# A change to a kernel

A Trainium2 kernel in raw Bass. Each change is traced through the code before it is run; then its result is given, and at the end why.

## The inputs

The reference program's inputs, by name, type and shape:

~~~text
x: float32 [2, 1024, 256]
ctx_1024: float32 [2, 77, 256]
mask_BxS2_bf1: bool [2, 77]
mask_Bx1x1xS2_ik0: int32 [2, 1, 1, 77]
L0_attn_Wq: float32 [256, 256]
L0_attn_Wk: float32 [256, 256]
L0_attn_Wv: float32 [256, 256]
L0_attn_Wo: float32 [256, 256]
L0_attn_W_down_kv: float32 [256, 64]
L0_attn_W_up_k: float32 [64, 256]
L0_attn_W_up_v: float32 [64, 256]
L0_xattn_Wq: float32 [256, 256]
L0_xattn_bq: float32 [256]
L0_xattn_Wk: float32 [256, 256]
L0_xattn_bk: float32 [256]
L0_xattn_Wv: float32 [256, 256]
L0_xattn_bv: float32 [256]
L0_xattn_Wo: float32 [256, 256]
L0_xattn_bo: float32 [256]
L0_ffn_w1: float32 [1024, 256]
L0_ffn_b1: float32 [1024]
L0_ffn_w2: float32 [256, 1024]
L0_ffn_b2: float32 [256]
L1_attn_Wq: float32 [256, 256]
L1_attn_bq: float32 [256]
L1_attn_Wk: float32 [256, 256]
L1_attn_bk: float32 [256]
L1_attn_Wv: float32 [256, 256]
L1_attn_bv: float32 [256]
L1_attn_Wo: float32 [256, 256]
L1_attn_bo: float32 [256]
L1_attn_random_matrix: float32 [16, 64]
L1_xattn_Wq: float32 [256, 256]
L1_xattn_bq: float32 [256]
L1_xattn_Wk: float32 [256, 256]
L1_xattn_bk: float32 [256]
L1_xattn_Wv: float32 [256, 256]
L1_xattn_bv: float32 [256]
L1_xattn_Wo: float32 [256, 256]
L1_xattn_bo: float32 [256]
L1_ffn_Wg: float32 [256, 8]
L1_ffn_bg: float32 [8]
L1_ffn_W1: float32 [8, 256, 1024]
L1_ffn_b1: float32 [8, 1024]
L1_ffn_W2: float32 [8, 1024, 256]
L1_ffn_b2: float32 [8, 256]
~~~

## The kernel

This version passes the check below. Parts that the changes do not touch are left out, as marked.

~~~python
from contextlib import ExitStack
import numpy as np
import concourse.bass as bass
from concourse import mybir
F32 = mybir.dt.float32
BF16 = mybir.dt.bfloat16
U32 = mybir.dt.uint32
I32 = mybir.dt.int32
ALU = mybir.AluOpType
ACT = mybir.ActivationFunctionType
AX = mybir.AxisListType.X
P = 128
B, S, D, H = 2, 1024, 256, 16
HD = D // H
T = B * S
KD = D // P
HP = P // HD
NT = T // P
TPG = 4
NG = NT // TPG
# ... lines 21 to 24 left out
F = 1024
FT = F // P
M = 64
E = 8
SLOT_TILES = 2 * NT + E - 1
SLOT = D + 2
IOTA = 40
LN_EPS = 1e-5
CLAMP = 10000.0
DECAY = 0.01 * 0.01
ROUND = 1.5 * 2.0 ** 23
def wait(eng, sem, value):
    if isinstance(value, int) and value <= 0:
        return
    eng.wait_ge(sem, value)
class Steps:
    def __init__(self, eng, sem, start=0):
        self.eng, self.sem, self.n = eng, sem, start
    def did(self, ins):
        ins.then_inc(self.sem, 1)
        self.n += 1
    def wait(self):
        self.eng.wait_ge(self.sem, self.n)
class Core:
    def __init__(self, nc):
        self.nc, self.block = nc, 0
        self.sems, self.zeroed = [], []
    def sb(self, ctx, name, shape, dt=F32):
        return ctx.enter_context(self.nc.sbuf_tensor(f"{name}_sb", list(shape), dt))
    def sem(self, name):
        self.sems.append(self.nc.alloc_semaphore(name=f"b{self.block}_{name}"))
        return self.sems[-1]
    def next_block(self):
        for s in self.zeroed:
            self.nc.release_semaphore(s)
        for s in self.sems:
            self.nc.gpsimd.sem_clear(s)
        self.sems, self.zeroed = [], self.sems
        self.block += 1
# ... lines 64 to 66 left out
    def start(self, eng):
        if not self.started:
            for dst, src in self.copies:
                eng.dma_start(dst, src).then_inc(self.done, 16)
        self.started = True
    def wait(self, eng):
        eng.wait_ge(self.done, 16 * len(self.copies))
# ... lines 74 to 87 left out
        def _(sp):
            for g in range(NG):
                b, q = divmod(g * TPG, QT)
                sp.dma_start(k.x[:, g * TPG:(g + 1) * TPG, :],
                             d["x"][b, q * P:(q + TPG) * P, :].rearrange("(t p) n -> p t n", p=P)).then_inc(x_in[g], 16)
            sp.dma_start(k.ident[:, :], d["c_ident"]).then_inc(small_in, 16)
            sp.dma_start(k.hmask[:, :], d["c_hmask"]).then_inc(small_in, 16)
            sp.wait_ge(small_in, 2 * 16)
        @block.vector
        def _(dve):
            for t in range(NT):
                if t % TPG == 0:
                    dve.wait_ge(x_in[t // TPG], 16)
                dve.bn_stats(k.stats[:, t, :], k.x[:, t, :])
    k.stats_known = True
def normalise(k, loads, keep=None):
# ... lines 104 to 106 left out
    xn_ready, turned, xt_done, loaded = k.sem("xn_ready"), k.sem("turned"), k.sem("xt_done"), k.sem("loaded")
    with ExitStack() as c, nc.Block() as block:
        sid = k.block
        mv = k.sb(c, f"mv{sid}", [P, NT, 2])
        var = k.sb(c, f"var{sid}", [P, NT])
        std = k.sb(c, f"std{sid}", [P, NT])
        std2 = k.sb(c, f"std2{sid}", [P, NT])
        rstd = k.sb(c, f"rstd{sid}", [P, NT])
# ... lines 115 to 119 left out
        def _(sp):
            for dst, src in loads:
                sp.dma_start(dst, src).then_inc(loaded, 16)
            wait(sp, loaded, 16 * len(loads))
# ... lines 124 to 152 left out
        def _(act):
            act.wait_ge(var_ready, 1)
            act.activation(std[:, :], var[:, :], ACT.Sqrt).then_inc(std_ready, 1)
            for g in range(NG):
                act.wait_ge(turned, g + 1)
                for kd in range(KD):
                    act.activation(k.xt[:, kd, g * G:(g + 1) * G], k.ps[:, 2 * (g % 2) + kd, :],
                                   ACT.Copy).then_inc(xt_done, 1)
        @block.tensor
        def _(pe):
            for g in range(NG):
                wait(pe, xt_done, KD * (g - 1))
                for j in range(TPG):
                    pe.wait_ge(xn_ready, g * TPG + j + 1)
                    for kd in range(KD):
                        last = pe.transpose(k.ps[:, 2 * (g % 2) + kd, j * P:(j + 1) * P],
                                            xn(g * TPG + j)[:, kd * P:(kd + 1) * P], k.ident[:, :])
                last.then_inc(turned, 1)
# ... lines 171 to 181 left out
        def _(sp):
            if bias is not None:
                sp.dma_start(bb[:, :], bias.partition_broadcast(P)).then_inc(bias_in, 16)
        @block.gpsimd
        def _(pool):
            if bias is not None:
                pool.wait_ge(bias_in, 16)
                for t in range(NT):
                    pool.tensor_tensor(k.x[:, t, :], k.x[:, t, :], bb[:, :], ALU.add).then_inc(biased, 1)
# ... lines 191 to 213 left out
        def _(act):
            for g in range(NG):
                act.wait_ge(turned, g + 1)
                wait(act, out_ready, (g - 1) * TPG)
                for kd in range(KD):
                    act.activation(at[:, kd, g % 2, :], k.ps[:, 2 * (g % 2) + kd, :], ACT.Copy).then_inc(at_done, 1)
        @block.vector
        def _(dve):
            for t in range(NT):
                if bias is not None:
                    dve.wait_ge(biased, t + 1)
                dve.wait_ge(out_ready, t + 1)
                dve.tensor_tensor(k.x[:, t, :], k.x[:, t, :], k.ps[:, 4 + t % TPG, 0:D], ALU.add).then_inc(added, 1)
                if t > 0:
                    dve.wait_ge(added, t)
                    dve.bn_stats(k.stats[:, t - 1, :], k.x[:, t - 1, :])
            dve.wait_ge(added, NT)
            dve.bn_stats(k.stats[:, NT - 1, :], k.x[:, NT - 1, :])
        k.stats_known = True
def latent_projections(k, v_heads, fade_in, stacks, later):
# ... lines 234 to 241 left out
    SLOTS = 6
    stored = [k.sem(f"stored{s}") for s in range(SLOTS)]
    fade_arrived = k.sem("fade_arrived")
    scale = 1.0 / 16.0
# ... lines 246 to 249 left out
    with ExitStack() as c, nc.Block() as block:
# ... lines 251 to 310 left out
        def _(dve):
            own = Steps(dve, bound_own)
            dve.tensor_tensor(wsum[:, :, :], k.w["wk_t"][:, :, :], k.w["wv_t"][:, :, :], ALU.add).then_inc(wsum_ready, 1)
            def apply_fade(e):
# ... lines 315 to 321 left out
                dve.tensor_tensor_reduce(out=rest[:, e % 4, :], in0=k.ps[:, n % 4, :], in1=fade[:, side, half * G:(half + 1) * G],
                                         scale=sign * (scale if is_query(e) else 1.0), scalar=-3.0e38, op0=ALU.mult, op1=ALU.max,
                                         accum_out=extremes[:, version, n:n + 1]).then_inc(faded, 1)
# ... lines 325 to 353 left out
        def _(pool):
            for e in range(NV):
                pool.wait_ge(part2_done, e + 1)
                pool.wait_ge(rest1_done, e + 1)
                pool.tensor_tensor(parts[:, e % SLOTS, 2, :], rest[:, e % 4, :], parts[:, e % SLOTS, 1, :],
                                   ALU.subtract).then_inc(part3_done, 1)
# ... lines 360 to 390 left out
        def _(sp):
# ... lines 392 to 412 left out
            later.wait(sp)
# ... lines 414 to 417 left out
    n, half = divmod(g, 2)
# ... lines 419 to 429 left out
def stacks_arrived(eng, stacks, g):
    eng.wait_ge(stacks.arrived[g % 3], 16 * sum(6 if x % 2 else 12 for x in range(g % 3, g + 1, 3)))
def latent_attention(k, v_heads, attn, decay, inner, stacks):
# ... lines 433 to 437 left out
    summed, mix_copied, mix_turned, inverted, weighted = (
        k.sem("summed"), k.sem("mix_copied"), k.sem("mix_turned"), k.sem("inverted"), k.sem("weighted"))
    constants, v_staged, split_own, clip_own, zeros_set = (
        k.sem("constants"), k.sem("v_staged"), k.sem("split_own"), k.sem("clip_own"), k.sem("zeros_set"))
    GROUPS = 2 * B * H // HEADS
    TILES = HEADS * TPG
# ... lines 444 to 479 left out
    with ExitStack() as c, nc.Block() as block:
        vh = k.sb(c, "v_head", [P, 2, HEADS, QT, VW])
        junk = k.sb(c, "faded_scores", [P, 2, S])
        peak = k.sb(c, "peak", [P, 2, TILES])
# ... lines 484 to 516 left out
        def _(pe):
# ... lines 518 to 555 left out
            def sum_values(s):
# ... lines 557 to 571 left out
                last.then_inc(summed, 1)
# ... lines 573 to 586 left out
            pe.wait_ge(constants, 1)
# ... lines 588 to 610 left out
        def _(pool):
# ... lines 612 to 614 left out
            pool.tensor_copy(ident_b[:, :], k.ident[:, :]).then_inc(constants, 1)
            pool.wait_ge(constants, 1)
            own.did(pool.memset(vh[:, :, :, :, HD:HD + 1], 1.0))
            def stage_values(n):
                b, first = divmod(n * HEADS, H)
                wait(pool, summed, (n - 1) * 2 * QT)
                pool.tensor_copy(vh[:, n % 2, :, :, 0:HD], v_heads[:, b * H + first:b * H + first + HEADS, :, :]).then_inc(v_staged, 1)
            def split_peaks(g):
# ... lines 623 to 632 left out
                pool.tensor_tensor(parts[2], peak_rest[:, :, :], parts[1], ALU.subtract).then_inc(peaks_split, 1)
                pool.wait_ge(peaks_split, g + 1)
            def select(g, i):
                s = g * QT + i
                lo = block_of(g, i) * P
                later = probs_of(s)[:, :, lo:lo + P]
# ... lines 639 to 657 left out
        def _(dve):
            def weight(g):
# ... lines 660 to 663 left out
                dve.reciprocal(inv[:, g % 2, :, :], o[:, :, :, HD]).then_inc(inverted, 1)
# ... lines 665 to 672 left out
            def highest(tile):
                g, x = divmod(tile, TILES)
                dve.wait_ge(scored, tile + 1)
                wait(dve, peaks_split, g - 1)
                wait(dve, peaked, tile - 1)
                dve.nop(nofuse=True)
                dve.tensor_tensor_reduce(out=junk[:, tile % 2, :], in0=tile_scores(tile), in1=inner[:, window(tile)],
                                         scale=1.0, scalar=-3.0e38, op0=ALU.mult, op1=ALU.max,
                                         accum_out=peak[:, g % 2, x:x + 1]).then_inc(peaked, 1)
# ... lines 682 to 697 left out
            def clipped_path():
                own = Steps(dve, clip_own)
                def clipped_highest(tile):
# ... lines 701 to 712 left out
                    dve.tensor_reduce(peak[:, g % 2, x:x + 1], junk[:, 0, :], AX, ALU.max).then_inc(peaked, 1)
# ... lines 714 to 756 left out
        def _(act):
            def exponential(g, i, h):
# ... lines 759 to 761 left out
                if h == 0:
                    wait(act, summed, s - 2)
                if h < HEADS:
                    out = probs_of(s)[:, h, :]
                else:
                    wait(act, summed, s - 3)
# ... lines 768 to 774 left out
            def copy_mix(g):
                act.wait_ge(summed, (g + 1) * QT)
# ... lines 777 to 792 left out
def context_operands(k, c, d, layer, mask, fill, fill_value):
# ... lines 794 to 796 left out
    o.tiles = [k.sb(c, f"ctx{sid}", [P, KD, B * C]), k.sb(c, f"bq{sid}", [P, KD]), k.sb(c, f"bk{sid}", [P, KD]),
               k.sb(c, f"bv{sid}", [C, D]), k.sb(c, f"mask{sid}", [P, B * C], mask.dtype), k.sb(c, f"fill{sid}", [P, P]),
               k.sb(c, f"keymask{sid}", [C, B], mask.dtype)]
    sources = [d["c_ctx_t"].rearrange("(k p) n -> p k n", p=P), d[f"L{layer}_xattn_bq"], d[f"L{layer}_xattn_bk"],
               d[f"L{layer}_xattn_bv"].partition_broadcast(C), mask.partition_broadcast(P), fill,
# ... lines 802 to 808 stand in the diff
    kv_ready, operands_done = k.sem("kv_ready"), k.sem("operands_done")
    q_ready, q_done = k.sem("q_ready"), k.sem("q_done")
    scored, peaked, peaks_split, peaks_turned, peaks_copied = (
        k.sem("scored"), k.sem("peaked"), k.sem("peaks_split"), k.sem("peaks_turned"), k.sem("peaks_copied"))
# ... lines 813 to 818 stand in the diff
    UNITS = NG * SLOTS
    VW = 32
    PARTS = 3
# ... lines 822 to 827 stand in the diff
        ctx_sb, bq_sb, bk_sb, bv_sb, mask_sb, fill_sb, keymask_sb = operands.tiles
        hidden = k.sb(c, f"hidden{sid}", [P, B * C])
# ... lines 830 to 841 left out
        peak = k.sb(c, f"peak{sid}", [P, TPG, RG, SLOTS])
        peak_rest = k.sb(c, f"peakrest{sid}", [P, RG, SLOTS])
        peak_parts = k.sb(c, f"peakparts{sid}", [P, 2, TPG, RG, 32], BF16)
        peak_t = k.sb(c, f"peakt{sid}", [P, T], BF16)
# ... lines 846 to 851 stand in the diff
        def set_of(t, half):
            i = 2 * t + half
            return [2, 0, 1][i % 3] if i < FIRST else 2
# ... lines 855 to 859 left out
        def _(pe):
# ... lines 861 to 869 left out
            def project(n):
# ... lines 871 to 874 left out
                for kd in range(KD):
                    last = pe.matmul(k.ps[:, q_bank(n), :], wq[:, kd, m * P:(m + 1) * P],
                                     k.xt[:, kd, g * G:(g + 1) * G], start=kd == 0, stop=kd == KD - 1)
                last.then_inc(q_ready, 1)
            def scores(t, half):
# ... lines 880 to 885 stand in the diff
                for kd in range(KD):
                    for r in range(2 * half, 2 * half + 2):
                        rows = slice(32 * r, 32 * r + 32)
                        last = pe.matmul(k.ps[:, 2 * set_of(t, half) + r % 2, kd * PAIR * C:(kd + 1) * PAIR * C],
# ... lines 890 to 958 left out
            for n in range(1, UNITS):
# ... lines 960 to 966 left out
                    turn_mix(n - SLOTS - 1)
                if n + AHEAD < NT:
                    scores(n + AHEAD, 1)
                if n % SLOTS == 2 and n + 2 < UNITS:
                    turn_peaks(n // SLOTS + 1)
            mix_values(UNITS - 1)
            for t in range(UNITS - SLOTS - 1, NT):
                turn_mix(t)
        @block.gpsimd
        def _(pool):
            own = Steps(pool, split_own)
            pool.memset(peak_parts[:, :, :, :, :], 0.0).then_inc(parts_zeroed, 1)
            pool.wait_ge(parts_zeroed, 1)
            for t in range(NT):
# ... lines 981 to 984 left out
                own.did(pool.tensor_copy(parts[0], peak[:, j, :, :]))
                own.wait()
                own.did(pool.tensor_tensor(peak_rest[:, :, :], peak[:, j, :, :], parts[0], ALU.subtract))
                own.wait()
                own.did(pool.tensor_copy(parts[1], peak_rest[:, :, :]))
# ... lines 990 to 998 stand in the diff
            own.did(dve.tensor_reduce(pick[:, :], k.ident[:, :].rearrange("p (r a n) -> p n r a", r=RG, n=SLOTS)[:, :, :, 0:PARTS],
                                      mybir.AxisListType.XY, ALU.add))
            own.did(dve.tensor_copy(ident_b[:, :], k.ident[:, :]))
# ... lines 1002 to 1023 left out
            def highest(t, half):
                n = 2 * t + half
                dve.wait_ge(scored, n + 1)
# ... lines 1027 to 1032 stand in the diff
            def weight(t):
                dve.wait_ge(mix_turned, t + 1)
                o = k.ps[:, turn_bank(t), :].rearrange("p (h d) -> p h d", d=VW)
                dve.reciprocal(inv[:, t % 2, :], o[:, :, HD]).then_inc(inverted, 1)
                dve.wait_ge(inverted, t + 1)
                dve.tensor_tensor(attn[:, t, 0:D].rearrange("p (h d) -> p h d", d=HD), o[:, :, 0:HD],
                                  inv[:, t % 2, :].unsqueeze(2).to_broadcast([P, H, HD]), ALU.mult).then_inc(weighted, 1)
            for t in range(AHEAD + 1):
                for half in range(2):
                    highest(t, half)
            for n in range(1, UNITS):
                if n + AHEAD < NT:
                    highest(n + AHEAD, 0)
                if n > SLOTS:
# ... lines 1047 to 1052 stand in the diff
        def _(act):
            def copy_q(n):
                g, m = divmod(n, KD)
                act.wait_ge(q_ready, n + 1)
                act.activation(qt[:, m, g * G:(g + 1) * G], k.ps[:, q_bank(n), :], ACT.Identity,
                               bias=bq_sb[:, m:m + 1]).then_inc(q_done, 1)
# ... lines 1059 to 1061 left out
            def exponential(n, half):
# ... lines 1063 to 1066 left out
                act.activation(pt[:, n % 2, 2 * half:2 * half + 2, :], k.ps[0:C, 2 * half:2 * half + 2, :], ACT.Exp,
                               bias=key_fill[:, b:b + 1]).then_inc(exp_done, 1)
# ... lines 1069 to 1079 left out
            for n in range(1, UNITS):
# ... lines 1081 to 1084 left out
                if n % SLOTS == 2 and n + 2 < UNITS:
                    copy_peaks(n // SLOTS + 1)
# ... lines 1087 to 1149 stand in the diff
        scr = k.sb(c, "f_scr", [P, 2, F])
# ... lines 1151 to 1163 stand in the diff
            sp.dma_start(b1b[:, :], b1.partition_broadcast(P)).then_inc(loaded, 16)
            sp.dma_start(b2b[:, :], b2.partition_broadcast(P)).then_inc(loaded, 16)
        def root(own, out, s, v, r, tmp, raw):
            own.did(own.eng.reciprocal(r, raw))
            own.wait()
            own.did(own.eng.tensor_tensor(tmp, v, r, ALU.mult))
# ... lines 1170 to 1176 left out
        def quant_scales(own, peak_, rms_, winv_):
            dve = own.eng
            own.did(dve.tensor_tensor(t1, peak_, rms_, ALU.mult))
            own.wait()
            own.did(dve.tensor_scalar(t1, t1, 1e-5, None, ALU.max))
            own.wait()
            own.did(dve.reciprocal(scl, t1))
# ... lines 1184 to 1273 stand in the diff
                act.activation(xqt[:, t % 2, :, :].rearrange("p k n -> p (k n)"), psb[:, t % 2, 0:KD * P],
                               ACT.Copy).then_inc(xqt_done, 1)
            copy_x(0)
            for t in range(NT):
# ... lines 1278 to 1280 left out
                act.activation(hh[:, t, :], pre[:, t % 2, :], ACT.Gelu).then_inc(gelu_done, 1)
                act.wait_ge(gelu_done, t + 1)
                wait(act, h_squared, t - 1)
# ... lines 1284 to 1294 stand in the diff
                pe.wait_ge(xq_ready, t + 1)
                wait(pe, xqt_done, t - 1)
# ... lines 1297 to 1302 stand in the diff
                wait(pe, pre_ready, t - 1)
                for n in range(NF):
                    for kd in range(KD):
                        last = pe.matmul(k.ps[:, 2 + 2 * (t % 2) + n, :], xqt[:, t % 2, kd, :],
                                         w1q[:, kd, n * 512:(n + 1) * 512], start=kd == 0, stop=kd == KD - 1)
# ... lines 1308 to 1311 left out
            def turn_h(t):
                pe.wait_ge(hq_ready, t + 1)
# ... lines 1314 to 1334 left out
def feature_attention(k, attn, wq, wk, wv, operands):
    nc = k.nc
    k.next_block()
    own_sem, operands_done = k.sem("own"), k.sem("operands_done")
# ... lines 1339 to 1346 left out
    RG = 4
# ... lines 1348 to 1353 left out
    with ExitStack() as c, nc.Block() as block:
# ... lines 1355 to 1474 left out
        def _(act):
            def copy_proj(n):
# ... lines 1477 to 1479 left out
                bias = bk_sb if g < NG else bq_sb
                act.activation(pj[:, g % 2, m, :], k.ps[:, 4 + m, :], ACT.Identity, bias=bias[:, m:m + 1]).then_inc(proj_done, 1)
            def exponential(n):
                act.wait_ge(x_ready, n + 1)
                wait(act, feat_done, n - 2)
                act.activation(low[:, n % 3, :], k.ps[:, 2 * (n % 2):2 * (n % 2) + 2, :].rearrange("p a n -> p (a n)"),
                               ACT.Relu, scale=-1.0).then_inc(negated, 1)
                act.wait_ge(negated, n + 1)
                act.activation(low[:, n % 3, :], low[:, n % 3, :], ACT.Exp, scale=-1.0).then_inc(exp_done, 1)
# ... lines 1489 to 1506 left out
        def _(dve):
            own = Steps(dve, own_sem)
# ... lines 1509 to 1549 left out
            def weight(t):
# ... lines 1551 to 1554 left out
                dve.reciprocal(inv[:, t % 2, :], den[:, t % 2, :]).then_inc(inverted, 1)
# ... lines 1556 to 1574 left out
def route(k, r, xn, scratch, wg, bg, b1, w2, b2):
    nc = k.nc
    k.next_block()
    loaded, weights_in, own_sem, gated, cw_done = (
        k.sem("loaded"), k.sem("weights_in"), k.sem("own"), k.sem("gated"), k.sem("cw_done"))
# ... lines 1580 to 1584 left out
    with ExitStack() as c, nc.Block() as block:
# ... lines 1586 to 1589 left out
        before = k.sb(c, "before", [P, P])
        numbers = k.sb(c, "numbers", [P, NT])
        ones = k.sb(c, "ones", [P, P])
# ... lines 1593 to 1601 left out
        both = k.sb(c, "both", [P, NT, E])
# ... lines 1603 to 1607 left out
        tiles = k.sb(c, "expert_tiles", [P, E])
# ... lines 1609 to 1617 left out
        def _(sp):
            sp.dma_start(wg_sb[:, :, :], wg.rearrange("(k p) n -> p k n", p=P)).then_inc(loaded, 16)
            sp.dma_start(bg_sb[:, :], bg.partition_broadcast(P)).then_inc(loaded, 16)
            sp.dma_start(b2_sb[:, :], b2).then_inc(loaded, 16)
            sp.dma_start(iota[:, :], k.iota_in).then_inc(loaded, 16)
            sp.dma_start(before[:, :], k.before_in).then_inc(loaded, 16)
            sp.dma_start(numbers[:, :], k.numbers_in).then_inc(loaded, 16)
# ... lines 1625 to 1631 left out
        def _(pool):
            pool.memset(ones[:, :], 1.0).then_inc(ones_set, 1)
            pool.wait_ge(k.slots_zeroed, 16)
            pool.wait_ge(placed, 1)
            pool.wait_ge(numbered, 2)
            for n in range(2 * NT):
                choice, t = divmod(n, NT)
                pool.indirect_dma_start(out=scratch.x[:, :], out_offset=bass.IndirectOffsetOnAxis(ap=r.slot[:, choice, t:t + 1], axis=0),
                                        in_=xn[:, t, :], in_offset=None).then_inc(scattered, 16)
            pool.wait_ge(scattered, 2 * NT * 16)
        @block.tensor
        def _(pe):
            pe.wait_ge(loaded, 96)
# ... lines 1645 to 1653 left out
            pe.matmul(k.ps[:, 7, NT * E:2 * NT * E], ones[:, :], hs, start=True, stop=True).then_inc(counted, 1)
# ... lines 1655 to 1664 left out
        def _(act):
            act.wait_ge(exp_ready, 1)
            act.activation(prob[:, :, :].rearrange("p t e -> p (t e)"), logit[:, :, :].rearrange("p t e -> p (t e)"),
                           ACT.Exp).then_inc(exp_done, 1)
            for g in range(NG):
                act.wait_ge(turned, g + 1)
                act.activation(cwt[:, g * TPG:(g + 1) * TPG, :].rearrange("p t n -> p (t n)"), k.ps[0:E, 1 + g, :],
                               ACT.Copy).then_inc(turned_done, 1)
        @block.vector
        def _(dve):
            own = Steps(dve, own_sem)
# ... lines 1676 to 1678 left out
            dve.wait_ge(loaded, 96)
# ... lines 1680 to 1684 left out
            dve.tensor_tensor(logit[:, :, :], logit[:, :, :], wide(m1[:, :]), ALU.subtract).then_inc(exp_ready, 1)
# ... lines 1686 to 1737 left out
def experts(k, r, scratch):
# ... lines 1739 to 1742 left out
    x_turned, x_copied, chosen = k.sem("x_turned"), k.sem("x_copied"), k.sem("chosen")
    pre_ready, h_done = k.sem("pre_ready"), k.sem("h_done")
    y_ready, y_copied, to_taken = k.sem("y_ready"), k.sem("y_copied"), k.sem("to_taken")
    BODY = 2
# ... lines 1747 to 1749 left out
    with ExitStack() as c, nc.Block() as block:
# ... lines 1751 to 1771 left out
        def _(sp):
            def step(i, s):
                n = i * BODY + s
                wait(sp, x_turned, n - 1)
                wait(sp, to_taken, n - 1)
                sp.dma_start(xs[:, s, :], scratch.x[bass.ds(n * P, P), :]).then_inc(x_in[s], 16)
            sp.dma_start(idle[:, :], k.idle_in).then_inc(idle_in, 16)
            bodies(sp, step)
        @block.tensor
        def _(pe):
            def turn_x(i, s):
# ... lines 1783 to 1789 left out
                last.then_inc(x_turned, 1)
# ... lines 1791 to 1803 left out
            def down(i, s):
# ... lines 1805 to 1812 left out
                last.then_inc(y_ready, 1)
# ... lines 1814 to 1824 left out
        def _(pool):
            def step(i, s):
                n = i * BODY + s
                pool.wait_ge(to_taken, n + 1)
                pool.wait_ge(y_copied, n + 1)
                pool.nop(nofuse=True)
                pool.indirect_dma_start(out=scratch.y[:, :], out_offset=bass.IndirectOffsetOnAxis(ap=to[:, s:s + 1], axis=0),
                                        in_=ys[:, s, :], in_offset=None).then_inc(y_out[s], 16)
            bodies(pool, step)
        @block.scalar
        def _(act):
            def copy_x(i, s):
                n = i * BODY + s
                u = s % 2
                act.wait_ge(x_turned, n + 1)
# ... lines 1840 to 1842 left out
            def hidden(i, s):
                n = i * BODY + s
                act.wait_ge(chosen, 2 * n + 2)
                wait(act, y_ready, n - 1)
# ... lines 1847 to 1861 left out
        def _(dve):
            def take_rows(i, s):
                u, later = s % 2, s // BODY
                dve.wait_ge(x_in[u], (i + later + 1) * 16)
                if not (isinstance(i, int) and i + later == 0):
                    dve.wait_ge(y_out[u], (i + later) * 16)
# ... lines 1868 to 1884 left out
            def step(i, s):
# ... lines 1886 to 1890 left out
                dve.wait_ge(y_ready, n + 1)
# ... lines 1892 to 1909 left out
        def _(sp):
            def fetch(n):
                g, choice = divmod(n, 2)
                wait(sp, added, (n - TPG + 1) * TPG)
                first = SLOT_TILES * P + (1 - choice) * T + g * G
                sp.dma_start(rows[:, n % TPG, :, :], scratch.y[first:first + G, :].rearrange("(t p) n -> p t n", p=P)
                             ).then_inc(y_in[n % TPG], 16)
            for n in range(2 * NG):
                fetch(n)
        @block.vector
        def _(dve):
            for n in range(2 * NG):
                g, choice = divmod(n, 2)
                dve.wait_ge(y_in[n % TPG], 16 * (n // TPG + 1))
                wait(dve, added, n * TPG)
                for j in range(TPG):
                    t = g * TPG + j
                    dve.scalar_tensor_tensor(out=k.x[:, t, :], in0=rows[:, n % TPG, j, :], scalar=r.weight[:, choice, t:t + 1],
                                             in1=k.x[:, t, :], op0=ALU.mult, op1=ALU.add).then_inc(added, 1)
        @block.scalar
        def _(act):
            for g in range(NG):
                act.wait_ge(added, 2 * TPG * (g + 1))
                b, q = divmod(g * TPG, QT)
                act.dma_start(out[b, q * P:(q + TPG) * P, :].rearrange("(t p) n -> p t n", p=P),
                              k.x[:, g * TPG:(g + 1) * TPG, :]).then_inc(stored, 16)
            act.wait_ge(stored, NG * 16)
# ... lines 1937 to 1948 left out
def program(nc, d, out):
    with ExitStack() as ctx:
# ... lines 1951 to 1953 left out
        attn = k.sb(ctx, "attn", [P, NT, SLOT])
        k.ident = k.sb(ctx, "ident", [P, P])
        k.hmask = k.sb(ctx, "hmask", [P, HP])
        k.iota_in, k.before_in, k.numbers_in, k.idle_in = d["c_iota"], d["c_before"], d["c_numbers"], d["c_idle"]
        k.ps = ctx.enter_context(nc.psum_tensor("banks", [P, 8, 512], F32))
# ... lines 1959 to 1963 left out
        with ExitStack() as c:
# ... lines 1965 to 1985 left out
            latent_attention(k, v_heads, attn, decay, inner, stacks)
            project_out(k, k.w["L0_attn_Wo"], None, attn)
        with ExitStack() as c:
            w1_raw = k.sb(c, "w1_raw", [P, KD, F])
# ... lines 1990 to 2007 stand in the diff
            normalise(k, loads + more)
            feature_attention(k, attn, w["L1_attn_Wq"], w["L1_attn_Wk"], w["L1_attn_Wv"], operands)
            project_out(k, w["L1_attn_Wo"], d["L1_attn_bo"], attn)
        with ExitStack() as c:
            r = Routing()
            r.w1 = k.sb(c, "experts_w1", [P, E, KD, F])
            r.w1_in = Incoming(nc, "experts_w1_in", [(r.w1[:, e, :, :], d["L1_ffn_W1"][e].rearrange("(k p) n -> p k n", p=P))
                                                     for e in range(E)])
            with ExitStack() as c2:
                w, loads = square_weights(k, c2, d, ["x1q", "x1k", "x1v", "x1o"])
                operands, more = context_operands(k, c2, d, 1, d["c_mask1"], d["c_fill1"], -1e9)
# ... lines 2019 to 2035 left out
def split3(v):
    rows = []
    for _ in range(3):
        m, e = np.frexp(v)
        part = np.trunc(m * 256.0) / 256.0 * 2.0 ** e
# ... lines 2041 to 2087 left out
~~~

## The check

Each version is built for the chip and then run in the instruction-level simulator with its race detector on. The run must end, and the outputs must be finite and agree with the reference within bounds. A version can fail by a data race, a semaphore race, a deadlock, NaN or inf, wrong values, a read of memory that it has not written, or a refusal by the build. The simulator fills memory that was never written with NaN and refuses most reads of bytes that still belong to an earlier tile.

## Change 1, to the kernel above

~~~diff
--- before.py
+++ after.py
@@ -802,7 +802,7 @@
                d[f"c_keymask{layer}"]]
     whole = [o.tiles[0][:, :, :]] + [a[:, :] for a in o.tiles[1:]]
     return o, list(zip(whole, sources))
-def cross_attention(k, attn, wq, wk, wv, operands, later):
+def cross_attention(k, attn, wq, wk, wv, operands, later, ternary=None):
     nc = k.nc
     k.next_block()
     own_sem = k.sem("own")
@@ -813,6 +813,7 @@
     split_own, parts_zeroed = k.sem("split_own"), k.sem("parts_zeroed")
     key_scored, exp_done, mixed, mix_copied = k.sem("key_scored"), k.sem("exp_done"), k.sem("mixed"), k.sem("mix_copied")
     mix_turned, inverted, weighted = k.sem("mix_turned"), k.sem("inverted"), k.sem("weighted")
+    summed, scaled, rounded = k.sem("summed"), k.sem("scaled"), k.sem("rounded")
     RG = 4
     PAIR = 2
     SLOTS = KD * PAIR
@@ -822,6 +823,7 @@
     AHEAD = 6
     FIRST = 10
     TAIL_BANKS = [7, 0, 2, 4]
+    TOTALS = 2 * NT - 5
     scale = 1.0 / 4.0
     with ExitStack() as c, nc.Block() as block:
         sid = k.block
@@ -846,6 +848,11 @@
         pt = k.sb(c, f"pt{sid}", [C, 2, RG, G])
         inv = k.sb(c, f"inv{sid}", [P, 2, H])
         mix = k.sb(c, f"mix{sid}", [P, 2, SLOTS, G])
+        if ternary is not None:
+            ones = k.sb(c, "ones_pp", [P, P])
+            part = k.sb(c, "abs_sums", [P, 2])
+            mean = k.sb(c, "abs_mean", [P, 2])
+            wsc = k.sb(c, "w_scale", [P, 2])
         @block.sync
         def _(sp):
             later.start(sp)
@@ -880,6 +887,9 @@
                 b, g, i = t // QT, t // TPG, 2 * t + half
                 pe.wait_ge(q_done, KD * (g + 1))
                 wait(pe, peaked, i - 2 if i < FIRST else i)
+                if i == TOTALS and ternary is not None:
+                    pe.wait_ge(summed, 3)
+                    pe.matmul(k.ps[:, 2 * set_of(t, half), 510:512], ones[:, :], part[:, :], start=True, stop=True)
                 for r in range(2 * half, 2 * half + 2):
                     pe.matmul(k.ps[:, 2 * set_of(t, half) + r % 2, 0:SLOTS * C], fill_b[32 * r:32 * r + 3, :],
                               hidden4[32 * r:32 * r + 3, b, :, :].rearrange("p s n -> p (s n)"), start=True, stop=True)
@@ -990,9 +1000,21 @@
                 own.wait()
                 pool.tensor_tensor(parts[2], peak_rest[:, :, :], parts[1], ALU.subtract).then_inc(peaks_split, 1)
                 pool.wait_ge(peaks_split, t + 1)
+            if ternary is not None:
+                rounds = Steps(pool, rounded)
+                pool.wait_ge(scaled, 1)
+                for i in range(2):
+                    raw = ternary.raws[i]
+                    rounds.did(pool.tensor_scalar(raw, raw, wsc[:, i:i + 1], ROUND, ALU.mult, ALU.add))
+                    rounds.wait()
+                    rounds.did(pool.tensor_scalar(raw, raw, ROUND + 1.0, ROUND - 1.0, ALU.min, ALU.max))
+                    rounds.wait()
+                    rounds.did(pool.tensor_scalar(ternary.quants[i], raw, -ROUND, 1.0, ALU.add, ALU.mult))
         @block.vector
         def _(dve):
             own = Steps(dve, own_sem)
+            if ternary is not None:
+                dve.memset(ones[:, :], 1.0).then_inc(summed, 1)
             own.did(dve.tensor_scalar(hidden[:, :], mask_sb[:, :], 0.0, None, ALU.is_equal))
             own.did(dve.tensor_scalar(key_fill[:, :], keymask_sb[:, :], 0.0, operands.fill, ALU.is_equal, ALU.mult))
             own.did(dve.tensor_reduce(parity[:, :], k.hmask[:, :].rearrange("p (a j) -> p j a", j=PAIR), AX, ALU.add))
@@ -1027,6 +1049,8 @@
                 if half == 0:
                     wait(dve, peaks_split, t - TPG + 1)
                 bank = 2 * set_of(t, half)
+                if n == TOTALS and ternary is not None:
+                    own.did(dve.tensor_scalar(mean[:, :], k.ps[:, bank, 510:512], 1.0 / (F * D), 1e-5, ALU.mult, ALU.max))
                 dve.tensor_reduce(peak[:, t % TPG, 2 * half:2 * half + 2, :],
                                   k.ps[:, bank:bank + 2, 0:SLOTS * C].rearrange("p r (s n) -> p r s n", n=C),
                                   AX, ALU.max).then_inc(peaked, 1)
@@ -1047,6 +1071,11 @@
                     weight(n - SLOTS - 1)
                 if n + AHEAD < NT:
                     highest(n + AHEAD, 1)
+                if n == 8 and ternary is not None:
+                    own.wait()
+                    dve.reciprocal(wsc[:, :], mean[:, :]).then_inc(scaled, 1)
+                    dve.wait_ge(scaled, 1)
+                    own.did(dve.reciprocal(ternary.winv[:, :], wsc[:, :]))
             for t in range(UNITS - SLOTS - 1, NT):
                 weight(t)
         @block.scalar
@@ -1087,63 +1116,30 @@
                 copy_mix(n - 1)
                 if n == 3:
                     copy_q(KD * 2 + n)
+                if n in (4, 5) and ternary is not None:
+                    i = n - 4
+                    later.wait(act)
+                    act.activation(ternary.quants[i], ternary.raws[i], ACT.Abs, accum_out=part[:, i:i + 1]).then_inc(summed, 1)
             copy_mix(UNITS - 1)
-def quantise_weights(k, raws, quants, winvs):
-    nc = k.nc
-    k.next_block()
-    own_sem, summed, totalled = k.sem("own"), k.sem("summed"), k.sem("totalled")
-    with ExitStack() as c, nc.Block() as block:
-        ones = k.sb(c, "ones_pp", [P, P])
-        tmp = [k.sb(c, f"rawtmp{i}", [P, F * KD]) for i in range(2)]
-        part = k.sb(c, "abs_sums", [P, 2])
-        mean = k.sb(c, "abs_mean", [P, 2])
-        wsc = k.sb(c, "w_scale", [P, 2])
-        @block.sync
-        def _(sp):
-            raws.start(sp)
-        @block.tensor
-        def _(pe):
-            pe.wait_ge(summed, 3)
-            pe.matmul(k.ps[:, 0, 0:2], ones[:, :], part[:, :], start=True, stop=True).then_inc(totalled, 1)
-        @block.scalar
-        def _(act):
-            raws.wait(act)
-            for i in range(2):
-                act.activation(tmp[i][:, :], raws.tiles[i][:, :], ACT.Abs, accum_out=part[:, i:i + 1]).then_inc(summed, 1)
-        @block.vector
-        def _(dve):
-            own = Steps(dve, own_sem)
-            dve.memset(ones[:, :], 1.0).then_inc(summed, 1)
-            raws.wait(dve)
-            dve.wait_ge(totalled, 1)
-            own.did(dve.tensor_scalar(mean[:, :], k.ps[:, 0, 0:2], 1.0 / (F * D), 1e-5, ALU.mult, ALU.max))
-            own.wait()
-            own.did(dve.reciprocal(wsc[:, :], mean[:, :]))
-            own.wait()
-            own.did(dve.reciprocal(winvs[:, :], wsc[:, :]))
-            for i in range(2):
-                own.did(dve.tensor_scalar(tmp[i][:, :], raws.tiles[i][:, :], wsc[:, i:i + 1], ROUND, ALU.mult, ALU.add))
-                own.wait()
-                own.did(dve.tensor_scalar(raws.tiles[i][:, :], tmp[i][:, :], -ROUND, -1.0, ALU.add, ALU.max))
-                own.wait()
-                own.did(dve.tensor_scalar(quants[i], raws.tiles[i][:, :], 1.0, None, ALU.min))
-            own.wait()
+class Ternary:
+    pass
 def ternary_ffn(k, w1q, w2q, winv, b1, b2):
     nc = k.nc
     k.next_block()
-    loaded, own_sem = k.sem("loaded"), k.sem("own")
+    loaded, own_sem, pool_own = k.sem("loaded"), k.sem("own"), k.sem("pool_own")
     var_ready, std_ready = k.sem("var_ready"), k.sem("std_ready")
-    squared, rms_ready = k.sem("squared"), k.sem("rms_ready")
+    squared, rms_ready, scaled = k.sem("squared"), k.sem("rms_ready"), k.sem("scaled")
+    shifts_ready, even_y, odd_y = k.sem("shifts_ready"), k.sem("even_y"), k.sem("odd_y")
     xq_ready, x_turned, xqt_done, up_ready, pre_ready, gelu_done = (
         k.sem("xq_ready"), k.sem("x_turned"), k.sem("xqt_done"), k.sem("up_ready"), k.sem("pre_ready"), k.sem("gelu_done"))
-    h_squared = k.sem("h_squared")
+    h_squared, x_biased, constants = k.sem("h_squared"), k.sem("x_biased"), k.sem("constants")
     hq_ready, h_turned, hqt_done, down_ready, added = (
         k.sem("hq_ready"), k.sem("h_turned"), k.sem("hqt_done"), k.sem("down_ready"), k.sem("added"))
+    even_h, odd_h = k.sem("even_h"), k.sem("odd_h")
     NF = F // 512
-    normalised, x_squared = k.sem("normalised"), k.sem("x_squared")
     with ExitStack() as c, nc.Block() as block:
         mv = k.sb(c, "f_mv", [P, NT, 2])
-        sm = k.sb(c, "f_small", [P, 11, NT])
+        sm = k.sb(c, "f_small", [P, 13, NT])
         b1b = k.sb(c, "f_b1", [P, F])
         b2b = k.sb(c, "f_b2", [P, D])
         y = k.sb(c, "f_y", [P, NT, D])
@@ -1151,13 +1147,14 @@
         xr = k.sb(c, "f_xr", [P, 2, D])
         xq = k.sb(c, "f_xq", [P, 2, D], BF16)
         identb = k.sb(c, "f_identb", [P, P], BF16)
+        rounding = k.sb(c, "f_rounding", [P, 1])
         xqt = k.sb(c, "f_xqt", [P, 2, KD, P], BF16)
         pre = k.sb(c, "f_pre", [P, 2, F])
         hh = k.sb(c, "f_h", [P, NT, F])
         hq = k.sb(c, "f_hq", [P, 2, F], BF16)
         hqt = k.sb(c, "f_hqt", [P, 2, FT, P], BF16)
         var, std, rstd, t1, ss, rms, peak, scl, xinv = (sm[:, i, :] for i in range(9))
-        ss2, peak2 = sm[:, 9, :], sm[:, 10, :]
+        ss2, peak2, shift, steps = (sm[:, i, :] for i in range(9, 13))
         psb = k.ps[:, :, :].rearrange("p a n -> p (a n)").bitcast(BF16).rearrange("p (a n) -> p a n", a=8)
         @block.sync
         def _(sp):
@@ -1184,90 +1181,106 @@
             own.wait()
             own.did(dve.tensor_scalar(scl, scl, 127.0, None, ALU.mult))
             own.wait()
+            dve.tensor_tensor(steps, scl, rms_, ALU.mult).then_inc(scaled, 1)
             own.did(dve.reciprocal(xinv, scl))
             own.wait()
             own.did(dve.tensor_scalar(xinv, xinv, winv_, None, ALU.mult))
             own.wait()
+        def y_ready(eng, t):
+            eng.wait_ge(odd_y if t % 2 else even_y, t // 2 + 1)
         @block.vector
         def _(dve):
             own = Steps(dve, own_sem)
             if not k.stats_known:
                 for t in range(NT):
                     own.did(dve.bn_stats(k.stats[:, t, :], k.x[:, t, :]))
-            own.did(dve.tensor_copy(identb[:, :], k.ident[:, :]))
-            own.wait()
+                own.wait()
             for t in range(NT):
                 own.did(dve.bn_aggr(mv[:, t, :], k.stats[:, t, :]))
             own.wait()
             dve.tensor_scalar(var, mv[:, :, 1], LN_EPS, None, ALU.add).then_inc(var_ready, 1)
             dve.wait_ge(std_ready, 1)
             root(own, rstd, ss, var, scl, t1, std)
-            for t in range(NT):
-                dve.tensor_scalar(y[:, t, :], k.x[:, t, :], mv[:, t, 0:1], rstd[:, t:t + 1],
-                                  ALU.subtract, ALU.mult).then_inc(normalised, 1)
-            for t in range(NT):
-                dve.wait_ge(normalised, t + 1)
-                own.did(dve.tensor_reduce(peak[:, t:t + 1], y[:, t, :], AX, ALU.max, apply_absolute_value=True))
-            own.wait()
-            dve.wait_ge(x_squared, NT)
-            dve.tensor_scalar(var, ss, 1.0 / D, LN_EPS, ALU.mult, ALU.add).then_inc(squared, 1)
+            dve.scalar_tensor_tensor(out=shift, in0=mv[:, :, 0], scalar=-1.0, in1=rstd, op0=ALU.mult,
+                                     op1=ALU.mult).then_inc(shifts_ready, 1)
+            own.did(dve.tensor_tensor(t1, mv[:, :, 1], rstd, ALU.mult))
+            own.wait()
+            own.did(dve.tensor_tensor(t1, t1, rstd, ALU.mult))
+            own.wait()
+            dve.tensor_scalar(var, t1, LN_EPS, None, ALU.add).then_inc(squared, 1)
             dve.wait_ge(rms_ready, 1)
             root(own, rms, ss, var, scl, t1, std)
+            for t in range(NT):
+                y_ready(dve, t)
+                own.did(dve.tensor_reduce(peak[:, t:t + 1], y[:, t, :], AX, ALU.max, apply_absolute_value=True))
+            own.wait()
             quant_scales(own, peak, rms, winv[:, 0:1])
-            def quantise_x(t):
-                wait(dve, x_turned, t - 1)
-                own.did(dve.tensor_scalar(xr[:, t % 2, :], y[:, t, :], rms[:, t:t + 1], scl[:, t:t + 1],
-                                          ALU.mult, ALU.mult))
-                own.wait()
-                dve.tensor_scalar(xq[:, t % 2, :], xr[:, t % 2, :], ROUND, -ROUND, ALU.add, ALU.add).then_inc(xq_ready, 1)
-            quantise_x(0)
-            quantise_x(1)
+            def highest(t):
+                dve.wait_ge(gelu_done, t + 1)
+                own.did(dve.tensor_reduce(peak2[:, t:t + 1], hh[:, t, :], AX, ALU.max, apply_absolute_value=True))
             dve.wait_ge(loaded, 32)
             for t in range(NT):
                 dve.wait_ge(up_ready, t + 1)
                 wait(dve, gelu_done, t - 1)
                 dve.scalar_tensor_tensor(out=pre[:, t % 2, :], in0=k.ps[:, 2 + 2 * (t % 2):4 + 2 * (t % 2), :].rearrange("p a n -> p (a n)"),
                                          scalar=xinv[:, t:t + 1], in1=b1b[:, :], op0=ALU.mult, op1=ALU.add).then_inc(pre_ready, 1)
-                if t + 2 < NT:
-                    quantise_x(t + 2)
                 if t > 0:
-                    dve.wait_ge(gelu_done, t)
-                    own.did(dve.tensor_reduce(peak2[:, t - 1:t], hh[:, t - 1, :], AX, ALU.max, apply_absolute_value=True))
-            dve.wait_ge(gelu_done, NT)
-            own.did(dve.tensor_reduce(peak2[:, NT - 1:NT], hh[:, NT - 1, :], AX, ALU.max, apply_absolute_value=True))
+                    highest(t - 1)
+            highest(NT - 1)
             own.wait()
             dve.wait_ge(h_squared, NT)
             dve.tensor_scalar(var, ss2, 1.0 / F, LN_EPS, ALU.mult, ALU.add).then_inc(squared, 1)
             dve.wait_ge(rms_ready, 2)
             root(own, rms, ss, var, scl, t1, std)
             quant_scales(own, peak2, rms, winv[:, 1:2])
+            dve.wait_ge(scaled, 2)
             def quantise_h(t):
+                if t % 2 == 0:
+                    wait(dve, hq_ready, t - 1)
+                    dve.tensor_scalar(pre[:, 0, :], hh[:, t, :], steps[:, t:t + 1], ROUND, ALU.mult, ALU.add).then_inc(even_h, 1)
+                dve.wait_ge(odd_h if t % 2 else even_h, t // 2 + 1)
                 wait(dve, h_turned, t - 1)
-                own.did(dve.tensor_scalar(pre[:, t % 2, :], hh[:, t, :], rms[:, t:t + 1], scl[:, t:t + 1],
-                                          ALU.mult, ALU.mult))
-                own.wait()
-                dve.tensor_scalar(hq[:, t % 2, :], pre[:, t % 2, :], ROUND, -ROUND, ALU.add, ALU.add).then_inc(hq_ready, 1)
-            for t in range(NT):
-                own.did(dve.tensor_tensor(k.x[:, t, :], k.x[:, t, :], b2b[:, :], ALU.add))
-            own.wait()
+                dve.tensor_scalar(hq[:, t % 2, :], pre[:, t % 2, :], -ROUND, None, ALU.add).then_inc(hq_ready, 1)
             quantise_h(0)
             quantise_h(1)
             for t in range(NT):
                 if t + 2 < NT:
                     quantise_h(t + 2)
+                dve.wait_ge(x_biased, t + 1)
                 dve.wait_ge(down_ready, t + 1)
                 dve.scalar_tensor_tensor(out=k.x[:, t, :], in0=k.ps[:, 6 + t % 2, 0:D], scalar=xinv[:, t:t + 1],
                                          in1=k.x[:, t, :], op0=ALU.mult, op1=ALU.add).then_inc(added, 1)
+        @block.gpsimd
+        def _(pool):
+            own = Steps(pool, pool_own)
+            pool.memset(rounding[:, :], ROUND).then_inc(constants, 1)
+            pool.tensor_copy(identb[:, :], k.ident[:, :]).then_inc(constants, 1)
+            pool.wait_ge(shifts_ready, 1)
+            for t in range(1, NT, 2):
+                pool.tensor_scalar(y[:, t, :], k.x[:, t, :], rstd[:, t:t + 1], shift[:, t:t + 1],
+                                   ALU.mult, ALU.add).then_inc(odd_y, 1)
+            pool.wait_ge(even_y, NT // 2)
+            pool.wait_ge(odd_y, NT // 2)
+            pool.wait_ge(scaled, 1)
+            pool.wait_ge(loaded, 32)
+            for t in range(NT):
+                own.did(pool.tensor_scalar(xr[:, t % 2, :], y[:, t, :], steps[:, t:t + 1], ROUND, ALU.mult, ALU.add))
+                own.wait()
+                wait(pool, x_turned, t - 1)
+                pool.tensor_scalar(xq[:, t % 2, :], xr[:, t % 2, :], -ROUND, 1.0, ALU.add, ALU.mult).then_inc(xq_ready, 1)
+                pool.wait_ge(xq_ready, t + 1)
+                pool.tensor_tensor(k.x[:, t, :], k.x[:, t, :], b2b[:, :], ALU.add).then_inc(x_biased, 1)
         @block.scalar
         def _(act):
             act.wait_ge(var_ready, 1)
             act.activation(std, var, ACT.Sqrt).then_inc(std_ready, 1)
-            for t in range(NT):
-                act.wait_ge(normalised, t + 1)
-                wait(act, x_squared, t - 1)
-                act.activation(scr[:, t % 2, 0:D], y[:, t, :], ACT.Square, accum_out=ss[:, t:t + 1]).then_inc(x_squared, 1)
-            act.wait_ge(squared, 1)
-            act.activation(std, var, ACT.Sqrt).then_inc(rms_ready, 1)
+            act.wait_ge(shifts_ready, 1)
+            for t in range(0, NT, 2):
+                act.activation(y[:, t, :], k.x[:, t, :], ACT.Identity, bias=shift[:, t:t + 1],
+                               scale=rstd[:, t:t + 1]).then_inc(even_y, 1)
+                if t == 2:
+                    act.wait_ge(squared, 1)
+                    act.activation(std, var, ACT.Sqrt).then_inc(rms_ready, 1)
             def copy_x(t):
                 act.wait_ge(x_turned, t + 1)
                 wait(act, up_ready, t - 1)
@@ -1284,11 +1297,20 @@
                 act.activation(scr[:, t % 2, :], hh[:, t, :], ACT.Square, accum_out=ss2[:, t:t + 1]).then_inc(h_squared, 1)
             act.wait_ge(squared, 2)
             act.activation(std, var, ACT.Sqrt).then_inc(rms_ready, 1)
+            act.wait_ge(scaled, 2)
+            act.wait_ge(constants, 2)
+            def round_h(t):
+                wait(act, hq_ready, t - 1)
+                act.activation(pre[:, 1, :], hh[:, t, :], ACT.Identity, bias=rounding[:, :],
+                               scale=steps[:, t:t + 1]).then_inc(odd_h, 1)
+            round_h(1)
             for t in range(NT):
                 act.wait_ge(h_turned, t + 1)
                 wait(act, down_ready, t - 1)
                 act.activation(hqt[:, t % 2, :, :].rearrange("p k n -> p (k n)"),
                                psb[:, 2 + t % 2, :], ACT.Copy).then_inc(hqt_done, 1)
+                if t % 2 == 0 and t + 3 < NT:
+                    round_h(t + 3)
         @block.tensor
         def _(pe):
             def turn_x(t):
@@ -1297,6 +1319,7 @@
                 for kd in range(KD):
                     last = pe.transpose(psb[:, t % 2, kd * P:(kd + 1) * P], xq[:, t % 2, kd * P:(kd + 1) * P], identb[:, :])
                 last.then_inc(x_turned, 1)
+            pe.wait_ge(constants, 2)
             turn_x(0)
             for t in range(NT):
                 pe.wait_ge(xqt_done, t + 1)
@@ -1990,18 +2013,19 @@
             w2_raw = k.sb(c, "w2_raw", [P, FT, D])
             raws = Incoming(nc, "ternary_raws", [(w1_raw[:, :, :], d["w1_t"].rearrange("(k p) n -> p k n", p=P)),
                                                  (w2_raw[:, :, :], d["w2_t"].rearrange("(k p) n -> p k n", p=P))])
-            raws.tiles = [a[:, :, :].rearrange("p k n -> p (k n)") for a in (w1_raw, w2_raw)]
+            w1q = k.sb(c, "w1q", [P, KD, F], BF16)
+            w2q = k.sb(c, "w2q", [P, FT, D], BF16)
+            ternary = Ternary()
+            ternary.winv = k.sb(c, "winv", [P, 2])
+            ternary.raws = [a[:, :, :].rearrange("p k n -> p (k n)") for a in (w1_raw, w2_raw)]
+            ternary.quants = [a[:, :, :].rearrange("p k n -> p (k n)") for a in (w1q, w2q)]
             with ExitStack() as c2:
                 w, loads = square_weights(k, c2, d, ["x0q", "x0k", "x0v", "x0o"])
                 operands, more = context_operands(k, c2, d, 0, d["c_mask0"], d["c_fill0"], -1e8)
                 normalise(k, loads + more)
-                cross_attention(k, attn, w["x0q"], w["x0k"], w["x0v"], operands, raws)
+                cross_attention(k, attn, w["x0q"], w["x0k"], w["x0v"], operands, raws, ternary)
                 project_out(k, w["x0o"], d["L0_xattn_bo"], attn)
-            w1q = k.sb(c, "w1q", [P, KD, F], BF16)
-            w2q = k.sb(c, "w2q", [P, FT, D], BF16)
-            winv = k.sb(c, "winv", [P, 2])
-            quantise_weights(k, raws, [a[:, :, :].rearrange("p k n -> p (k n)") for a in (w1q, w2q)], winv)
-            ternary_ffn(k, w1q, w2q, winv, d["L0_ffn_b1"], d["L0_ffn_b2"])
+            ternary_ffn(k, w1q, w2q, ternary.winv, d["L0_ffn_b1"], d["L0_ffn_b2"])
         with ExitStack() as c:
             w, loads = square_weights(k, c, d, ["L1_attn_Wq", "L1_attn_Wk", "L1_attn_Wv", "L1_attn_Wo"])
             operands, more = feature_operands(k, c, d)
~~~

### Trace

1. The hunks in order.
- Signature: `ternary=None`; new semaphores `summed, scaled, rounded`; `TOTALS = 2 * NT - 5`.
- Tiles: `ones`, `part`, `mean`, `wsc` for the ternary call only.
- PE `scores`: one matmul into columns 510:512 when `i == TOTALS`.
- Pool: rounding of `ternary.raws` into `ternary.quants` after the peak loop.
- DVE: `ones` memset, `mean` in `highest`, `wsc` and `winv` at `n == 8`.
- ACT: Abs sums at n = 4 and 5. `quantise_weights` goes.
- `ternary_ffn`: `sm` 11 to 13 rows, `rounding` added; y split between ACT (even) and Pool (odd); x quantising, `identb` and the b2 add on Pool; h rounding split between DVE (even) and ACT (odd).
- `program`: `w1q`, `w2q`, `winv` allocated before the cross block.

2. Sum of weights. Is `part` complete before the matmul? ACT does `later.wait(act)`, then Abs with `accum_out=part[:, i:i + 1]).then_inc(summed, 1)` at n = 4 and 5; DVE's memset gives the third. `pe.wait_ge(summed, 3)` asks for all three increments, so two sources cause no ambiguity. The DMAs were started by `later.start(sp)`.

3. Can that PE wait close a cycle? NT = 16, so TOTALS = 27, t = 13, half = 1. PE issues it at n = 7, since n + AHEAD = 13. ACT must finish n = 5, whose end is `copy_mix(4)`. UNITS = 16, and the PE loop runs up to its n = 7 scores without this wait. Lines 960 to 966 and 1081 to 1084 are left out, but nothing printed makes ACT's n = 5 need a later PE trip.

4. Which bank? `set_of(13, 1)`: i = 27 is at least FIRST, so set 2, banks 4 and 5. The totals go to bank 4, columns 510:512. `wait(pe, peaked, 27)` precedes, so DVE has finished reading unit 26 there. The following fill matmul takes r = 2, r % 2 = 0, the same bank, under the same waits. Does its `start=True` destroy the totals? The Trainium skill's PSUM page says `first_mm` clears bits, not data, and unwritten bytes stay readable by VectorE. Score columns end at SLOTS*C = 4C; the line defining C is left out, and 510 is clear whenever C is at most 127.

5. The read: `highest(13, 1)` has n = 27 and waits `scored` for 28. That increment is on the last score matmul, after the totals matmul on PE, where matmuls complete in program order (TensorE page). Then `mean` reads `k.ps[:, bank, 510:512]` with bank = 4. PE's next write there is `scores(14, 0)`, waiting `peaked` 28, an increment on the reduce that follows `mean` in DVE's strict FIFO. The `mean` read precedes the reduce that raises `peaked` 28, so the bank is free; closed.

6. `wsc`: at n = 8 `own.wait()` covers `mean`; `reciprocal(wsc)` increments `scaled`; `dve.wait_ge(scaled, 1)` precedes `winv`. Pool waits `scaled` 1 and reads `wsc[:, i:i + 1]`. Could Pool's overwriting of `quants` race with ACT's Abs output there? Chain: Abs, `summed` 3, PE, `scored`, `mean`, `wsc`, `scaled`, Pool. Ordered, as are the in-place writes of `raws`. Pool's loop over 16 peaks waits for DVE's `highest` and PE's `peaks_turned`, and nothing printed waits for the rounding after it, so no cycle is seen.

7. Values: w*wsc + ROUND rounds to an integer since ROUND = 12582912 has unit spacing; ROUND ± 1 is exact; the clamp and -ROUND give -1, 0, 1, exact in BF16. Operands are SBUF, so Pool can access them. The Abs result is BF16 junk, but `part` is F32.

8. Space. During the layer 0 cross block `w1q` and `w2q` add 8 KiB beside 16 KiB of raws, plus 536 bytes of small tiles. The layer 1 block holds `experts_w1`, 8*2*1024*4 = 64 KiB, beside the same attention, so layer 0 is smaller on the printed tiles. Each new tile precedes the inner stack.

9. `ternary_ffn`, start. `range(9, 13)` gives four rows for four names, and `sm` has 13. `bn_aggr` reads stats from the previous block or after the inner `own.wait()`. `shift` = -mean*rstd, then `shifts_ready`. `var` = var*rstd² + eps replaces the mean square of y, which has zero mean: equal in value. `var` is rewritten after `std_ready` 1, so ACT has read it. The second root reuses `t1` only after `rms_ready`, which follows `squared`.

10. y: ACT writes t = 0, 2, ..., 14 on `even_y`; Pool writes 1, ..., 15 on `odd_y`. ACT stops at t = 2 for `squared` 1, which DVE issues without needing y. DVE waits `t // 2 + 1`: 1 for t = 0 and 1, 8 for t = 14 and 15. Does Pool's b2 add touch `k.x` while ACT reads it? `pool.wait_ge(even_y, NT // 2)` and the `odd_y` wait finish every reader first. `loaded` 32 covers b2b.

11. x quantising: `steps` comes before `scaled` 1. Pool at t waits `own` between `xr` and `xq`, and `wait(pool, x_turned, t - 1)` frees slot t % 2. `xq_ready` t + 1 is waited, freeing `xr`. DVE overwrites `steps` and `rms` later: Pool's t = 15 leads by `xq_ready`, PE, `up_ready` 16 to DVE. PE reads `identb` after `constants` 2, and ACT reads `rounding` after the same.

12. h quantising. Old readers of `pre`: DVE has waited `gelu_done` 16 in `highest`, and ACT waits `gelu_done` itself. DVE even t writes `pre[:, 0]` after `hq_ready` t - 1, so t - 2 was read; ACT odd t has the same wait on `pre[:, 1]`. `hq` is guarded by `h_turned` t - 1.

13. Deadlock? `round_h(1)` needs nothing; DVE issues 0 and 1. ACT t = 0 copies, then `round_h(3)` waits `hq_ready` 2, already due. DVE t = 0 issues 2 and adds tile 0 after `down_ready` 1, whose copy ACT issued. DVE t = 1 takes `odd_h` 2. ACT t = 2 needs `h_turned` 3, then `round_h(5)` waits `hq_ready` 4, given by DVE t = 1. At t = 12 ACT does `round_h(15)`; eight odd calls in all. No cycle, given PE turns and multiplies in the order its printed waits imply (lines 1314 on are left out).

14. Removed waits: `normalised` and `x_squared` leave with their users. The residual add waits `x_biased` t + 1, Pool's write. Unwaited final increments such as `rounded` 6 end with the block; `xt_done` in `normalise` likewise ends above its last PE wait.

15. No fault is found. The riskiest access is the totals in bank 4, closed by `scored` 28 before the read and `peaked` 28 after it; unprinted C and PE lines leave some doubt. The forecast is a pass.

Verdict before the run: it passes the check (chance of passing: 77 in 100).

### Result

The version passed the check. It also gave the right result on a Trainium2 chip.

## Why change 1 passed

A near version failed with a data race:

~~~text
PsumBankConflict: PSUM bank conflict (core 0): DVE READ(banks) and the earlier PE WRITE(banks) both use PSUM bank 4, partitions 0-31, and nothing orders them: the earlier instruction is PE instruction #3003 and engine DVE is only synchronized with PE instructions through #3002.
Prior Instruction I-18324 :  PE Matmult wait:S[b7_summed]>=3 out=[dt.float32@banks_set+2558:[[4096, 128], [1, 2]]] in=[dt.float32@abs_sums_sb_set:[[2, 128], [1, 2]], dt.float32@ones_pp_sb_set:[[128, 128], [1, 128]]] start_tensor_calc=True stop_tensor_calc=True tile_size=(128, 128) tile_position=(0, 0)  update:S[b7_totalled]++1
[cut]
~~~

From that version to this one (the hunks that bear on the fault; one other is left out):

~~~diff
--- before.py
+++ after.py
@@ -824,4 +824,5 @@
     FIRST = 10
     TAIL_BANKS = [7, 0, 2, 4]
+    TOTALS = 2 * NT - 5
     scale = 1.0 / 4.0
     with ExitStack() as c, nc.Block() as block:
@@ -887,4 +888,7 @@
                 pe.wait_ge(q_done, KD * (g + 1))
                 wait(pe, peaked, i - 2 if i < FIRST else i)
+                if i == TOTALS and ternary is not None:
+                    pe.wait_ge(summed, 3)
+                    pe.matmul(k.ps[:, 2 * set_of(t, half), 510:512], ones[:, :], part[:, :], start=True, stop=True)
                 for r in range(2 * half, 2 * half + 2):
                     pe.matmul(k.ps[:, 2 * set_of(t, half) + r % 2, 0:SLOTS * C], fill_b[32 * r:32 * r + 3, :],
@@ -976,7 +980,4 @@
                 if n % SLOTS == 2 and n + 2 < UNITS:
                     turn_peaks(n // SLOTS + 1)
-                if n == 7 and ternary is not None:
-                    pe.wait_ge(summed, 3)
-                    pe.matmul(k.ps[:, 4, 510:512], ones[:, :], part[:, :], start=True, stop=True).then_inc(totalled, 1)
             mix_values(UNITS - 1)
             for t in range(UNITS - SLOTS - 1, NT):
@@ -1049,4 +1050,6 @@
                     wait(dve, peaks_split, t - TPG + 1)
                 bank = 2 * set_of(t, half)
+                if n == TOTALS and ternary is not None:
+                    own.did(dve.tensor_scalar(mean[:, :], k.ps[:, bank, 510:512], 1.0 / (F * D), 1e-5, ALU.mult, ALU.max))
                 dve.tensor_reduce(peak[:, t % TPG, 2 * half:2 * half + 2, :],
                                   k.ps[:, bank:bank + 2, 0:SLOTS * C].rearrange("p r (s n) -> p r s n", n=C),
@@ -1070,6 +1073,4 @@
                     highest(n + AHEAD, 1)
                 if n == 8 and ternary is not None:
-                    dve.wait_ge(totalled, 1)
-                    own.did(dve.tensor_scalar(mean[:, :], k.ps[:, 4, 510:512], 1.0 / (F * D), 1e-5, ALU.mult, ALU.max))
                     own.wait()
                     dve.reciprocal(wsc[:, :], mean[:, :]).then_inc(scaled, 1)
~~~

The easiest place to break was the new two-column matmul into a score bank. In `scores(13, 1)`, i = 27 selects set 2, so it writes bank 4, which DVE reads for its peaks.

The passing version issues it after `wait(pe, peaked, i - 2 if i < FIRST else i)` (27 units read) and before the score matmuls whose last one raises `scored`. DVE reads the totals to form `mean` only after `dve.wait_ge(scored, n + 1)`, 28. Matmuls complete in program order (TensorE page), so that count covers the totals too. The `mean` read precedes the reduce that raises `peaked` to 28, which `scores(14, 0)` waits for.

The near version issued the matmul at `if n == 7` after `scores(13, 1)`, with no wait on `peaked` between. DVE was then released by `scored` while the matmul could still be writing bank 4. The message says DVE is "only synchronized with PE instructions through #3002", and the totals matmul is #3003. The reading instruction is not named; it is likely the reduce in `highest(13, 1)`. `totalled` guarded only the later `mean` read.

The PSUM page gives the rule: two engines on one bank and quadrant collide even at disjoint columns.

The trace in hindsight. Steps 4 and 5 decided it: `peaked` 27 before the write, `scored` 28 before the read, `peaked` 28 before the next score.

Step 3 says ACT's trip n = 5 has as its "end" `copy_mix(4)`; the Abs that raises `summed` comes after it, so the PE wait depends on that Abs.

Step 8's "536 bytes" fits `ones`, `part`, `mean` and `wsc`; the moved `winv` adds 8, making 544. Its closing sentence, "Each new tile precedes the inner stack", is true only of `w1q`, `w2q` and `winv`; `cross_attention` allocates `ones`, `part`, `mean` and `wsc` inside that stack.

Steps 3, 6 and 13 lean on left-out waits, step 4 on the unseen C, and step 5 on no other PE write to bank 4. The pass settles these for the simulator run, and the chip's right result agrees.

To carry over. When a small matmul borrows spare columns of a PSUM bank, check that it is issued after the wait that frees the bank and before the matmul whose semaphore releases the other engine's reader, even if the columns are disjoint.
